# A change to a kernel

A Trainium2 kernel in raw Bass. Each change is traced through the code before it is run; then its result is given, and at the end why.

## The inputs

The reference program's inputs, by name, type and shape:

~~~text
x: float32 [3125, 128]
src: int32 [103125]
dst: int32 [103125]
edge_attr_32: float32 [103125, 32]
edge_attr_64: float32 [103125, 64]
edge_weight: float32 [103125]
L0_gnn_weight: float32 [128, 128]
L0_gnn_bias: float32 [128]
L1_gnn_rad_w0: float32 [64, 256]
L1_gnn_rad_b0: float32 [256]
L1_gnn_rad_w1: float32 [256, 128]
L1_gnn_rad_b1: float32 [128]
L1_gnn_sph_w0: float32 [32, 256]
L1_gnn_sph_b0: float32 [256]
L1_gnn_sph_w1: float32 [256, 128]
L1_gnn_sph_b1: float32 [128]
L1_gnn_wq: float32 [128, 128]
L1_gnn_wk: float32 [128, 128]
L1_gnn_wv: float32 [128, 128]
~~~

## The kernel

This version passes the check below. Parts that the changes do not touch are left out, as marked.

~~~python
from contextlib import ExitStack
import concourse.bass as bass
from concourse import mybir
P = 128
WIN = 42
PARTS = 3
DIGITS = 64
TILES = 4
GE = P * TILES
HEADS, HD = 8, 16
RAD, SPH, HID = 64, 32, 256
EPS = 1e-5
# ... lines 13 to 17 left out
CHUNK = 4
# ... lines 19 to 88 left out
def build(nc, x, x_pad, src_idx, src_e, dst_e, dst_row, dst_first, cut_e, rad_t, sph_t, w_l0, b_l0, rad_w0, rad_b0,
          rad_w1, rad_b1, sph_w0, sph_b0, sph_w1, sph_b1, wq, wk, wv, out):
    N, D = x.shape
    NB = x_pad.shape[1]
    NP = NB * P
    G = dst_row.shape[0]
    COLS = G * TILES
    WINDOWS1, WINDOWS2 = -(-NP // NARROW), -(-NP // WIN)
    QROWS = PARTS * WIN
    PAIRS = G // 2
    UNITS = (PAIRS + 1) // 2
    COLS1 = UNITS * GATHERED + 1
    DENSE = COLS - COLS1
    COUNTED = DENSE // 2
    assert DENSE % 2 == 0 and COUNTED == 9 * (UNITS - 1) // 2
    KEYS = NB * NARROW
    LEN = 2 * SPAN_BATCHES
    PRODUCTS = -(-COUNTED // (SPANS * SPAN_BATCHES))
    assert UNROLL1 == CLOSE and 2 * SPANS * SPAN_BATCHES == 9 * CLOSE and PRODUCTS == (UNITS - 2) // CLOSE + 1
    MLPS2 = G - UNITS
    LAST_SPANS = -(-(COUNTED - (PRODUCTS - 1) * SPANS * SPAN_BATCHES) // SPAN_BATCHES)
    DEG_COLS = 18
    DEG_STEPS = -(-COLS // DEG_COLS)
    assert (DEG_STEPS - FIRST - LAST) % UNROLL == 0
    CHUNKS = -(-NB // CHUNK)
    XS_DVE = 0, NB * 3 // 10, NB * 6 // 10
    XS_ACT = NB * 6 // 10, NB * 8 // 10, NB
    HI = NP // DIGITS
    with ExitStack() as ctx:
        def sb(name, shape, dt=F32):
            return ctx.enter_context(nc.sbuf_tensor(name, shape, dt))
        def shared(name, shape, dt):
            with nc.sbuf_tensor(name, shape, dt) as tile:
                return tile
        def sem(name):
            return ctx.enter_context(nc.semaphore(name))
        def sems(name, k):
            return [sem(f"{name}{i}") for i in range(k)]
        relrow_d = nc.dram_tensor("relrow_d", (G, GE), BF16).ap()
        xs_d = nc.dram_tensor("xs_d", (NP, D), F32).ap()
        kv_d = nc.dram_tensor("kv_d", (NP, 2 * D), F32).ap()
        w_d = nc.dram_tensor("w_d", (PAIRS * P, TILES * D), F32).ap()
        q_d = nc.dram_tensor("q_d", (NP + WIN, PARTS, D), BF16).ap()
        acc = sb("acc", [P, NP + WIDE])
        nodes = sb("nodes", [P, NB, D])
        rounded = shared("rounded", [P, RING2 * TILES * 2 * D], F32R)
        arena = sb("arena", [P, RING2 * TILES * 2 * D])
        spare = shared("spare", [P, SPANS * NB * WIDE], F32)
        count = sb("count", [P, SPANS * NB * WIDE], F32R)
        xs_hi = shared("xs_hi", [P, NB, D], F32R)
        late = sb("late", [P, 3 * 2 * GE + GE + 64])
        idx = sb("idx", [P, 4, 2 * TILES], I32)
        onehot = sb("onehot", [P, 2, 2 * TILES + 2, WIN])
        qwin = sb("qwin", [P, 2, D], BF16)
        xraw = sb("xraw", [RAD, 3, 2, GE])
        xsplit = sb("xsplit", [P, 2, 2, GE], F32R)
        hid = sb("hid", [P, 2, 4, GE])
        w_sb = sb("w_sb", [P, 2, TILES * D])
        red = sb("red", [P, 2, TILES, HEADS])
        alpha = sb("alpha", [P, TILES, HEADS])
        rel0 = sb("rel0", [P, COLS])
        rel1 = sb("rel1", [P, COLS1])
        rel = sb("rel", [P, COLS])
        cut = sb("cut", [P, COLS])
        relrow0 = sb("relrow0", [PAIRS, 2, GE])
        relrow = sb("relrow", [PAIRS, 2, GE], BF16)
        base_f = sb("base_f", [P, PAIRS])
        base_i = sb("base_i", [1, PAIRS], I32)
        base1_f = sb("base1_f", [P, UNITS])
        base1_i = sb("base1_i", [1, UNITS], I32)
        off = sb("off", [P, 1])
        passes_i = sb("passes_i", [1, 2], I32)
        spread = sb("spread", [P, 8])
        tile_f = sb("tile_f", [P, DENSE])
        coff = sb("coff", [P, DENSE])
        coff_i = sb("coff_i", [1, DENSE // 2], I32)
        span_f = sb("span_f", [1, PRODUCTS * SPANS])
        span_i = sb("span_i", [1, PRODUCTS * SPANS], I32)
        near = sb("near", [P, DENSE])
        hi8 = sb("hi8", [P, DENSE])
        key = sb("key", [P, DENSE])
        low_f = sb("low_f", [P, DENSE])
        iota_key = sb("iota_key", [P, KEYS], BF16)
        low_hot = sb("low_hot", [P, 2 * HOTS, LO], BF16)
        key_hot = sb("key_hot", [P, 2 * HOTS, KEYS], BF16)
        iota_win = sb("iota_win", [P, WIN])
        iota_part = sb("iota_part", [P, 1])
        iota_row = sb("iota_row", [1, WIN, PARTS])
        ident = sb("ident", [P, P])
        ones = sb("ones", [P, P])
        small = sb("small", [P, 16])
        dinv = sb("dinv", [P, NB])
        deg = sb("deg", [P, NB])
        deg_odd = sb("deg_odd", [P, NB])
        w_l0_sb = sb("w_l0_sb", [P, D])
        b_l0_sb = sb("b_l0_sb", [P, D])
        wqkv = sb("wqkv", [P, 3 * D])
        w0_raw = sb("w0_raw", [P, 2, HID])
        w0_hi = sb("w0_hi", [P, 2, HID], F32R)
        w0_lo = sb("w0_lo", [P, 2, HID], F32R)
        b0 = sb("b0", [P, 4])
        w1 = sb("w1", [P, 4, D])
        b1_rows = sb("b1_rows", [2, D])
        table = sb("table", [P, 1])
        b1_full = sb("b1_full", [P, D])
        stats = sb("stats", [P, NB, 6])
        shift = sb("shift", [P, NB])
        meanvar = sb("meanvar", [P, NB, 2])
        rstd = sb("rstd", [P, NB])
        dst_f = sb("dst_f", [P, COLS])
        def part(tile, at, n):
            return tile[:, at:at + n], at + n
        def part_bf(tile, at, n):
            return tile[:, at:at + n // 2].bitcast(BF16), at + n // 2
        def part_i(tile, at, n):
            return tile[:, at:at + n].bitcast(I32), at + n
        prod, to = part(late, 0, 2 * TILES * D)
        prod = prod.rearrange("p (k f) -> p k f", k=2)
        msg, to = part(late, to, 2 * TILES * D)
        msg = msg.rearrange("p (k t f) -> p k t f", k=2, t=TILES)
        relrow_sb, to = part_bf(late, to, 4 * GE)
        relrow_sb = relrow_sb.rearrange("p (k e) -> p k e", k=4)
        onehot_t, to = part_bf(late, to, 2 * GE)
        onehot_t = onehot_t.rearrange("p (k e) -> p k e", k=2)
        dst_ei, to = part_i(late, 0, COLS)
        tile_i, to = part_i(late, to, COLS)
        dst_rowi, to = part_i(late, to, 2 * GE)
        dst_rowi = dst_rowi[0:PAIRS, :].rearrange("p (k e) -> p k e", k=2)
        base_bi, to = part_i(late, to, PAIRS)
        gath1 = [part(arena, at, 2 * TILES * D)[0]
                 for at in (0, 2 * TILES * D, 2 * (RING2 - 1) * TILES * D, 2 * (RING2 - 2) * TILES * D)]
        xs_sb, to = part(arena, 4 * TILES * D, NB * D)
        xs_sb = xs_sb.rearrange("p (b f) -> p b f", b=NB)
        check, to = part(arena, to, COLS + 2 * DENSE)
        src_i, to = part_i(arena, to, COLS)
        dig_i, _ = part_i(arena, 0, 2 * COLS)
        dig_i = dig_i.rearrange("p (k e) -> p k e", k=2)
        hi_hot, to = part_bf(arena, 0, 4 * HI * DEG_COLS)
        hi_hot = hi_hot.rearrange("p (k t a) -> p k t a", k=4, t=DEG_COLS)
        lo_hot, to = part_bf(arena, 4 * TILES * D, 4 * DIGITS * DEG_COLS)
        lo_hot = lo_hot.rearrange("p (k t a) -> p k t a", k=4, t=DEG_COLS)
        digits = hid[:, :, :, :].rearrange("p a b c -> p (a b c)")
        half_i, _ = part_i(digits, 2 * DEG_STEPS * DEG_COLS, 2 * DENSE)
        half_i = half_i.rearrange("p (k e) -> p k e", k=2)
        dig, to = part_bf(digits, 0, 4 * DEG_STEPS * DEG_COLS)
        dig = dig.rearrange("p (j c k) -> p j c k", j=2, k=2)
        gath2 = arena[:, :].rearrange("p (k f) -> p k f", k=RING2)
        counts = count[:, :].rearrange("p (k h w) -> p k h w", k=SPANS, h=NB)
        q_rest = prod
        q_parts, to = part_bf(spare, 0, 4 * 3 * CHUNK * D)
        xs_lo = rounded[:, 4 * TILES * D:4 * TILES * D + NB * D].rearrange("p (b f) -> p b f", b=NB)
        q_parts = q_parts.rearrange("p (k t f) -> p k t f", k=4, t=3)
        kv_out = arena[:, 0:4 * CHUNK * 2 * D].rearrange("p (c b f) -> p c b f", c=4, b=CHUNK)
        def blocks(c):
            return range(CHUNK * c, min(NB, CHUNK * (c + 1)))
        bank = [ctx.enter_context(nc.psum_tensor(f"bank{i}", [P, 512], F32)) for i in range(8)]
        hid_ps = bank[0:3]
        w1_ps, w2_ps = bank[4:5], bank[3:5]
        count_ps = bank[3], bank[5], bank[6]
        sum1_ps = bank[7][:, 0:WIN]
        span_ps = bank[7][:, 3 * WIN:3 * WIN + SPANS * WIDE]
        q_ps = bank[5:7]
        sum2_ps = bank[7][:, 0:WIN]
        s_dst = sem("s_dst")
        s_dig = sem("s_dig")
        s_src = sem("s_src")
        s_wts = sem("s_wts")
        s_const = sem("s_const")
        s_part = sem("s_part")
        s_whi = sem("s_whi")
        s_cast = sem("s_cast")
        s_table = sem("s_table")
        s_split = sem("s_split")
        s_biased = sem("s_biased")
        s_pre = sem("s_pre")
        s_set = sem("s_set")
        s_viol = sem("s_viol")
        s_hot = sem("s_hot")
        s_degmm = sem("s_degmm")
        s_degp = sem("s_degp")
        s_xsa = sem("s_xsa")
        s_xs = sem("s_xs")
        s_bias = sem("s_bias")
        s_biasc = sem("s_biasc")
        s_pass1 = sem("s_pass1")
        s_fill = sem("s_fill")
        s_batch = sem("s_batch")
        s_count = sem("s_count")
        s_add = sem("s_add")
        s_span = sem("s_span")
        s_wide = sem("s_wide")
        s_zero = sem("s_zero")
        s_ready = sem("s_ready")
        s_sent = sem("s_sent")
        s_ahead = sem("s_ahead")
        s_tile = sem("s_tile")
        s_idx1 = sems("s_idx1_", 4)
        s_gath1 = sems("s_gath1_", 2 * RING1)
        s_hot1 = sem("s_hot1")
        s_sum1 = sem("s_sum1")
        s_acc1 = sem("s_acc1")
        s_conv = sem("s_conv")
        s_row = sem("s_row")
        s_bn = sem("s_bn")
        s_mv = sem("s_mv")
        s_var = sem("s_var")
        s_std = sem("s_std")
        s_inv = sem("s_inv")
        s_shift = sem("s_shift")
        s_norm = sem("s_norm")
        s_tr = sem("s_tr")
        s_trc = sem("s_trc")
        s_projq = sem("s_projq")
        s_hi = sem("s_hi")
        s_rest = sem("s_rest")
        s_mid = sem("s_mid")
        s_lo = sem("s_lo")
# ... lines 306 to 327 left out
        s_red = sem("s_red")
        s_al = sem("s_al")
        s_msg = sem("s_msg")
# ... lines 331 to 342 left out
        def chunks_in(slot, k):
            return len(range(slot, CHUNKS, k))
# ... lines 345 to 379 left out
        def _(sp):
# ... lines 381 to 400 left out
            sp.dma_start(nodes[:, :, :], x_pad).then_inc(s_wts, 16)
# ... lines 402 to 498 left out
            for c in range(CHUNKS):
                n, rows = len(blocks(c)), slice(blocks(c)[0] * P, (blocks(c)[-1] + 1) * P)
                sp.wait_ge(s_projc, blocks(c)[-1] // 2 + 1)
                sp.dma_start(kv_d[rows, :].rearrange("(b p) f -> p b f", p=P),
                             kv_out[:, c % 4, 0:n, :]).then_inc(s_kvt[c % 4], 16)
            for c in range(CHUNKS):
                n, rows = len(blocks(c)), slice(blocks(c)[0] * P, (blocks(c)[-1] + 1) * P)
# ... lines 506 to 563 left out
            for c in range(CHUNKS):
                sp.wait_ge(s_fnorm, blocks(c)[-1] + 1)
                full = [b for b in blocks(c) if (b + 1) * P <= N]
                if full:
                    sp.dma_start(out[full[0] * P:(full[-1] + 1) * P, :].rearrange("(b p) f -> p b f", p=P),
                                 nodes[:, full[0]:full[-1] + 1, :]).then_inc(s_out, 16)
            if N % P:
                sp.dma_start(out[N // P * P:N, :], nodes[0:N % P, N // P, :]).then_inc(s_out, 16)
            sp.wait_ge(s_out, 16 * (-(-(N // P) // CHUNK) + (1 if N % P else 0)))
        @block.gpsimd
        def _(pool):
# ... lines 575 to 599 left out
            step(pool.tensor_scalar(mid_row, base_f[:, :], (WIN - 1) / 2, None, ALU.add))
            v = step(pool.tensor_scalar(mid_row1, base1_f[:, :], (WIN - 1) / 2, None, ALU.add))
# ... lines 602 to 613 left out
            v = step(pool.tensor_scalar(mid_tile, tile_f[:, :], (NARROW - 1) / 2, None, ALU.add))
# ... lines 615 to 627 left out
            assert v == SET.coff, v
            step(pool.tensor_copy(span_f[0:1, 0:whole], spans(tile_f)[0:1, :, 0]))
            v = step(pool.tensor_copy(span_f[0:1, whole:PRODUCTS * SPANS],
                                      tile_f[0:1, rest:rest + 1].to_broadcast([1, PRODUCTS * SPANS - whole])))
            assert v == SET.spans, v
            pool.wait_ge(s_whi, 1)
            v = step(pool.tensor_tensor(w0_lo[:, :, :], w0_raw[:, :, :], w0_hi[:, :, :].bitcast(F32), ALU.subtract))
            step_wait(v)
            for j in (1, 3):
                own = slice(j * SPH, (j + 1) * SPH)
                v = step(pool.tensor_tensor(w0_hi[own, 1, :], w0_raw[own, 1, :], w0_hi[own, 1, :].bitcast(F32), ALU.subtract))
            assert v == SET.w0, v
            step_wait(v)
            pool.wait_ge(s_pre, PRE.passes)
            n_pass1 = passes(pool, 1)
            pool.wait_ge(s_xs, 64)
            def gather(pair, j, s_idx, s_gath, gath, table, width):
                k = pair.sub(2, j, 2 * pair.total).slot(len(s_gath))
                pool.sem_inc(s_go, 1)
                for t in range(TILES):
                    pool.indirect_dma_start(gath[:, k, t * width:(t + 1) * width], None, table,
                                            bass.IndirectOffsetOnAxis(ap=idx[:, pair.slot(4), j * TILES + t:j * TILES + t + 1], axis=0)
                                            ).then_inc(s_gath[k], 16)
            def sweep1(s):
                pool.wait_ge(s_idx1[s.slot(4)], s.round(4) * 16 + 16)
                if not s.before(RING1):
                    pool.wait_ge(s_sum1, (s - RING1).tick + 1)
                elif not s.before(2):
                    pool.wait_ge(s_pass1, s.p * PASS1 + PASS1)
                pool.sem_inc(s_go, 1)
                for t in range(tiles1(s)):
                    pool.indirect_dma_start(gath1[s.slot(RING1)][:, t * D:(t + 1) * D], None, xs_d,
                                            bass.IndirectOffsetOnAxis(ap=idx[:, s.slot(4), t:t + 1], axis=0)
                                            ).then_inc(s_gath1[2 * s.slot(RING1) + t // TILES], 16)
            def sweep2(s):
                for pair in pairs2(s):
                    pool.wait_ge(s_idx2[pair.slot(4)], pair.round(4) * 16 + 16)
                    for j in range(2):
                        group = pair.sub(2, j, G)
                        if not group.before(RING2):
                            pool.wait_ge(s_msg, (group - RING2).tick + 1)
                        gather(pair, j, s_idx2, s_gath2, gath2, kv_d, 2 * D)
            def start_over(s_gath, done, s_again):
                pool.sem_inc(s_go, 1)
                pool.inc_swdge_sem(s_gath, done, mode="sub")
                pool.sem_inc(s_again, 1)
            with pool.Fori(0, n_pass1) as p:
                steps1(pool, sweep1, p)
                pool.wait_ge(s_acc1, p * UNITS + UNITS)
                start_over(s_gath1, [16 * (TILES - j) * len(range(b, UNITS, RING1)) + (16 if j and b == (UNITS - 1) % RING1 else 0)
                                     for b in range(RING1) for j in range(2)], s_again[0])
            for c in range(CHUNKS):
                own = nodes[:, blocks(c)[0]:blocks(c)[-1] + 1, :]
                pool.tensor_tensor(own, own, b_l0_sb[:, :].unsqueeze(1).to_broadcast([P, len(blocks(c)), D]),
                                   ALU.add).then_inc(s_biased, 1)
            n_pass2 = passes(pool, 2)
            for j in range(4):
                pool.wait_ge(s_kvt[j], 16 * chunks_in(j, 4))
            with pool.Fori(0, n_pass2) as p:
                steps2(pool, sweep2, p)
                pool.wait_ge(s_acc2, p * PAIRS + PAIRS)
                start_over(s_gath2, [16 * TILES * ((G + RING2 - 1 - j) // RING2) for j in range(RING2)], s_again[1])
        @block.scalar
        def _(act):
            act.wait_ge(s_pre, PRE.digits)
            act.activation(dig[:, 1, 0:COLS, :], dig_i[:, 1, :].unsqueeze(2).to_broadcast([P, COLS, 2]),
                           ACT.Copy).then_inc(s_dig, 1)
            act.wait_ge(s_dst, 48)
            act.activation(base_f[:, :], base_bi[:, :], ACT.Copy).then_inc(s_cast, 1)
            act.activation(base1_f[:, :], tile_i[:, 0:UNITS * GATHERED].rearrange("p (k t) -> p k t", t=GATHERED)[:, :, 0],
                           ACT.Copy).then_inc(s_cast, 1)
            act.activation(dst_f[:, :], dst_ei[:, :], ACT.Copy).then_inc(s_cast, 1)
            act.activation(tile_f[:, :].rearrange("p (k t) -> p k t", t=2),
                           tile_i[:, COLS1:COLS].rearrange("p (k t) -> p k t", t=2)[:, :, 0:1].to_broadcast([P, COUNTED, 2]),
                           ACT.Copy).then_inc(s_cast, 1)
            act.wait_ge(s_tile, 16)
            act.activation(relrow0[:, :, :], dst_rowi[:, :, :], ACT.Copy).then_inc(s_cast, 1)
            act.wait_ge(s_wts, WEIGHTS)
            act.activation(w0_hi[:, :, :], w0_raw[:, :, :], ACT.Copy).then_inc(s_whi, 1)
            act.activation(wqkv[:, 0:D], wqkv[:, 0:D], ACT.Copy, scale=1.0 / (HD ** 0.5 * AVG_NEIGHBORS)).then_inc(s_whi, 1)
            act.wait_ge(s_const, 6)
            act.activation(count[:, :], ones[:, 0:1].to_broadcast([P, SPANS * NB * WIDE]), ACT.Copy, scale=0.0).then_inc(s_fill, 1)
            act.activation(acc[:, :], ones[:, 0:1].to_broadcast([P, NP + WIDE]), ACT.Copy, scale=0.0).then_inc(s_fill, 1)
            act.wait_ge(s_pre, PRE.deg)
            act.activation(dinv[:, :], dinv[:, :], ACT.Sqrt).then_inc(s_degp, 1)
            act.activation(table[:, :], b0[:, 0:1], ACT.Silu).then_inc(s_table, 1)
            act.wait_ge(s_pre, PRE.dinv)
            for b in range(XS_ACT[0], NB):
                act.activation(xs_sb[:, b, :], nodes[:, b, :], ACT.Copy, scale=dinv[:, b:b + 1]).then_inc(s_xsa, 1)
            xs_rows = xs_d.rearrange("(b p) f -> p b f", p=P)
            for j in range(2):
                act.wait_ge(s_pre, PRE.xs + j)
                act.dma_start(xs_rows[:, XS_DVE[j]:XS_DVE[j + 1], :],
                              xs_sb[:, XS_DVE[j]:XS_DVE[j + 1], :]).then_inc(s_xs, 16)
                act.wait_ge(s_xsa, XS_ACT[j + 1] - XS_ACT[0])
                act.dma_start(xs_rows[:, XS_ACT[j]:XS_ACT[j + 1], :],
                              xs_sb[:, XS_ACT[j]:XS_ACT[j + 1], :]).then_inc(s_xs, 16)
            act.wait_ge(s_pre, PRE.xs + 1)
            act.wait_ge(s_xsa, NB - XS_ACT[0])
            act.wait_ge(s_cast, CAST.rows)
            act.activation(xs_hi[:, :, :], xs_sb, ACT.Copy).then_inc(s_table, 1)
            act.wait_ge(s_bias, 1)
            act.activation(b1_full[:, :], bank[4][:, 0:D], ACT.Copy).then_inc(s_biasc, 1)
            act.wait_ge(s_pre, PRE.half)
            act.activation(low_f[:, :], half_i[:, 0, :], ACT.Copy).then_inc(s_cast, 1)
            act.activation(hi8[:, :], half_i[:, 1, :], ACT.Copy, scale=float(NARROW)).then_inc(s_cast, 1)
            act.wait_ge(s_cast, CAST.all)
            act.wait_ge(s_biasc, 1)
            act.wait_ge(s_pre, PRE.passes)
            n_pass1 = passes(act, 1)
# ... lines 738 to 765 left out
                    clear_counts(product(s))
                act.wait_ge(mlp1.s_w, s.tick + 1)
                if not s.before(2):
                    act.wait_ge(s_wstore[s.slot(2)], ((s - 2).round(2) + 1) * 16)
                act.activation(w_sb[:, s.slot(2), :], w1_ps[0][:, :], ACT.Copy).then_inc(s_wcopy, 1)
                if not s.is_last():
                    act.wait_ge(s_wcopy, s.tick + 1)
                    seed_bias(w1_ps[0][:, :], mlp1)
                else:
                    clear_counts(product(s))
            def clear_counts(k):
                act.wait_ge(s_span, k.tick + 1)
                for j in range(spans_in(k)):
                    act.activation(counts[:, j, :, :], counts[:, j, :, :].bitcast(F32), ACT.Copy,
                                   scale=0.0).then_inc(s_zero, 1 + SPANS - spans_in(k) if j == 0 else 1)
            act.sem_inc(s_ready, 1)
            with act.Fori(0, n_pass1) as p:
                act.wait_ge(s_sent, p + 1)
                steps1(act, sweep1, p)
                act.wait_ge(s_zero, (p * PRODUCTS + PRODUCTS) * SPANS)
                act.wait_ge(s_wcopy, p * UNITS + UNITS)
                act.sem_inc(s_ready, 1)
            def root(c, s_var, s_std):
                act.wait_ge(s_var, c + 1)
                r = rstd[:, blocks(c)[0]:blocks(c)[-1] + 1]
                act.activation(r, r, ACT.Sqrt).then_inc(s_std, 1)
            def scaled(c, row, s_shift, s_norm):
                act.wait_ge(s_shift, c + 1)
                for b in blocks(c):
                    act.activation(nodes[:, b, :], row(b), ACT.Identity, bias=shift[:, b:b + 1],
                                   scale=rstd[:, b:b + 1]).then_inc(s_norm, 1)
            def copy_transposes(c):
                act.wait_ge(s_tr, c + 1)
                cols = slice(0, len(blocks(c)) * P)
                own = slice(blocks(c)[0] * P, (blocks(c)[-1] + 1) * P)
                act.activation(acc[:, own], bank[2 + c % 2][:, cols], ACT.Copy).then_inc(s_trc, 1)
            def q_hi(c):
                cols = slice(0, len(blocks(c)) * D)
                act.wait_ge(s_projq, c + 1)
                if c >= 4:
                    act.wait_ge(s_qt[c % 4], 48 * (c // 4) + (48 if c % 4 == 1 else 0))
                act.activation(q_parts[:, c % 4, 0, cols], bank[4 + c % 2][:, cols], ACT.Copy).then_inc(s_hi, 1)
            def q_mid(c):
                cols = slice(0, len(blocks(c)) * D)
                act.wait_ge(s_rest, c + 1)
                act.activation(q_parts[:, c % 4, 1, cols], q_rest[:, c % 2, cols], ACT.Copy).then_inc(s_mid, 1)
            def copy_kv(c):
                if c >= 4:
                    act.wait_ge(s_kvt[c % 4], c // 4 * 16)
                for b in blocks(c)[::2]:
                    n = min(2, NB - b)
                    act.wait_ge(s_proj, b + n)
                    act.activation(kv_out[:, c % 4, b % CHUNK:b % CHUNK + n, :].rearrange("p b f -> p (b f)"),
                                   bank[6 + b // 2 % 2][:, 0:n * 2 * D], ACT.Copy).then_inc(s_projc, 1)
            def layer0_row(b):
                return nodes[:, b, :]
            def layer1_row(b):
                return bank[b // CHUNK][:, b % CHUNK * P:(b % CHUNK + 1) * P]
            root(0, s_var, s_std)
            root(1, s_var, s_std)
            scaled(0, layer0_row, s_shift, s_norm)
            for c in range(CHUNKS + 1):
                if c < CHUNKS:
                    copy_transposes(c)
                if c + 1 < CHUNKS:
                    scaled(c + 1, layer0_row, s_shift, s_norm)
                if c >= 1:
                    copy_kv(c - 1)
                if c + 2 < CHUNKS:
                    root(c + 2, s_var, s_std)
            for c in range(CHUNKS + 1):
                if c < CHUNKS:
                    q_hi(c)
                if c >= 1:
                    q_mid(c - 1)
            def sweep2(s):
                first = s.sub(4, 0, G)
                for j, m in enumerate(mlps2(s)):
                    activate(m, mlp2)
                    if not m.before(1) and not m.is_last():
                        group = first + (j or -1)
                        act.wait_ge(s_msg, group.tick + 1)
                        seed_bias(w2_ps[(m - 1).slot(2)][:, :], mlp2)
            n_pass2 = passes(act, 2)
            with act.Fori(0, n_pass2) as p:
                steps2(act, sweep2, p)
                act.wait_ge(s_acc2, p * PAIRS + PAIRS)
            root(0, s_fvar, s_fstd)
            root(1, s_fvar, s_fstd)
            for c in range(CHUNKS):
                scaled(c, layer1_row, s_fshift, s_fnorm)
                if c + 2 < CHUNKS:
                    root(c + 2, s_fvar, s_fstd)
        @block.tensor
        def _(pe):
            b1_wide = b1_rows[:, :].unsqueeze(1).to_broadcast([2, TILES, D])
            def count_src(s):
                b = s.slot(4)
                pe.wait_ge(s_hot, s.n + 1)
                for t in range(DEG_COLS):
                    half = t % 2 * DIGITS
                    mm = pe.matmul(bank[1][half:half + DIGITS, 0:HI], lo_hot[:, b, t, :], hi_hot[:, b, t, :],
                                   start=(isinstance(s.n, int) and s.n == 0 and t < 2),
                                   stop=(isinstance(s.n, int) and s.n == DEG_STEPS - 1 and t >= DEG_COLS - 2),
                                   skip_group_check=True)
                mm.then_inc(s_degmm, 1)
            run_steps(pe, DEG_STEPS, count_src)
            pe.wait_ge(s_wts, WEIGHTS)
            pe.wait_ge(s_const, 8)
            pe.matmul(bank[4][:, :], ones[0:2, :], b1_wide, start=True, stop=True).then_inc(s_bias, 1)
            pe.wait_ge(s_pre, PRE.viol)
            pe.matmul(bank[0][:, 0:1], ones[:, :], small[:, 2:3], start=True, stop=True).then_inc(s_viol, 1)
            pe.wait_ge(s_pre, PRE.passes)
            n_pass1, n_pass2 = passes(pe, 1), passes(pe, 2)
            pe.wait_ge(s_whi, 2)
            pe.wait_ge(s_set, SET.w0)
            pe.wait_ge(s_biasc, 1)
            def layer1(s, mlp, chunks=range(4)):
                b = s.slot(2)
                if 0 in chunks:
# ... lines 886 to 914 left out
            def add_tile(rows, b, k, n):
                return pe.matmul(bank[7][:, 0:3 * WIN], rows, onehot[:, b, k:k + 3, :].rearrange("p t n -> p (t n)"),
# ... lines 917 to 983 left out
            def convolve(c):
                if c >= 2:
                    pe.wait_ge(s_row, blocks(c - 2)[-1] + 1)
                for b in blocks(c):
                    at = b % CHUNK * D
                    mm = pe.matmul(bank[c % 2][:, at:at + D], acc[:, b * P:(b + 1) * P], w_l0_sb[:, :],
                                   start=True, stop=True, skip_group_check=True)
                mm.then_inc(s_conv, 1)
            def transpose(c):
                if c >= 2:
                    pe.wait_ge(s_trc, c - 1)
                for b in blocks(c):
                    pe.wait_ge(s_norm, b + 1)
                    at = b % CHUNK * P
                    mm = pe.transpose(bank[2 + c % 2][:, at:at + P], nodes[:, b, :], ident[:, :])
                mm.then_inc(s_tr, 1)
            def project_kv(c):
                pe.wait_ge(s_trc, c + 1)
                for b in blocks(c):
# ... lines 1003 to 1005 left out
                    pe.matmul(bank[6 + b // 2 % 2][:, to:to + 2 * D], acc[:, b * P:(b + 1) * P], wqkv[:, D:3 * D],
                              start=True, stop=True, skip_group_check=True).then_inc(s_proj, 1)
            def project_q(c):
                if c >= 2:
                    pe.wait_ge(s_rest, c - 1)
                for b in blocks(c):
                    at = b % CHUNK * P
                    mm = pe.matmul(bank[4 + c % 2][:, at:at + D], acc[:, b * P:(b + 1) * P], wqkv[:, 0:D],
# ... lines 1014 to 1017 left out
            for c in range(CHUNKS):
                if c + 2 < CHUNKS:
# ... lines 1020 to 1023 left out
            project_kv(CHUNKS - 1)
            for c in range(CHUNKS):
                project_q(c)
            pe.wait_ge(s_projc, (NB + 1) // 2)
            pe.wait_ge(s_rest, CHUNKS)
# ... lines 1029 to 1091 left out
            for c in range(CHUNKS):
                for b in blocks(c):
                    at = b % CHUNK * P
                    mm = pe.transpose(bank[c][:, at:at + P], acc[:, b * P:(b + 1) * P], ident[:, :])
                mm.then_inc(s_ftr, 1)
        @block.vector
        def _(dve):
# ... lines 1099 to 1131 left out
            for own, half in ((deg, 0), (deg_odd, DIGITS)):
                by_half = bank[1][half:half + DIGITS, 0:HI].rearrange("p (b h) -> p h b", h=2)
# ... lines 1134 to 1136 left out
            v = pre(dve.tensor_tensor(deg[:, :], deg[:, :], deg_odd[:, :], ALU.add))
# ... lines 1138 to 1143 left out
            v = pre(dve.scalar_tensor_tensor(out=dinv[:, :], in0=deg[:, :], scalar=0.5, in1=dinv[:, :],
                                             op0=ALU.is_gt, op1=ALU.mult))
# ... lines 1146 to 1148 left out
            for j in range(2):
                own = slice(XS_DVE[j], XS_DVE[j + 1])
                v = pre(dve.tensor_tensor(xs_sb[:, own, :], nodes[:, own, :],
                                          dinv[:, own].unsqueeze(2).to_broadcast([P, own.stop - own.start, D]),
                                          ALU.mult))
# ... lines 1154 to 1163 left out
            v = pre(dve.scalar_tensor_tensor(out=small[:, 1:2], in0=small[:, 1:2], scalar=NARROW / 2 - 0.25,
                                             in1=small[:, 0:1], op0=ALU.is_gt, op1=ALU.add))
            pre_wait(v)
            v = pre(dve.scalar_tensor_tensor(out=small[:, 2:3], in0=small[:, 6:7], scalar=(WIDE - NARROW + 1) / 2 - 0.25,
                                             in1=small[:, 1:2], op0=ALU.is_gt, op1=ALU.add))
# ... lines 1169 to 1173 left out
            v = pre(dve.tensor_scalar(small[:, 3:4], bank[0][:, 0:1], 0.5, None, ALU.is_lt))
            pre_wait(v)
            pre(dve.tensor_scalar(passes_i[:, 0:1], small[0:1, 3:4], float(1 - WINDOWS1), float(WINDOWS1),
                                  ALU.mult, ALU.add))
            v = pre(dve.tensor_scalar(passes_i[:, 1:2], small[0:1, 3:4], float(1 - WINDOWS2), float(WINDOWS2),
                                      ALU.mult, ALU.add))
# ... lines 1180 to 1182 left out
            v1 = pre(dve.tensor_scalar(base1_f[:, :], base1_f[:, :], small[:, 3:4], None, ALU.mult))
            pre(dve.tensor_scalar(span_f[:, :], span_f[:, :], small[0:1, 3:4], None, ALU.mult))
            pre(dve.tensor_scalar(coff_i[:, :], coff[0:1, :].rearrange("p (k t) -> p k t", t=2)[:, :, 0], small[0:1, 3:4], None, ALU.mult))
            pre(dve.tensor_scalar(small[:, 5:6], small[:, 3:4], float(WIN - NARROW), float(NARROW), ALU.mult, ALU.add))
            v_t = pre(dve.tensor_scalar(tile_f[:, :], tile_f[:, :], small[:, 3:4], None, ALU.mult))
# ... lines 1188 to 1199 left out
            def start_pass1(p):
                own = slice(0, COLS1)
                dve.tensor_scalar(base1_i[:, :], base1_f[0:1, :], off[0:1, 0:1], None, ALU.add).then_inc(s_pass1, 1)
                dve.tensor_scalar(span_i[:, :], span_f[:, :], off[0:1, 0:1], None, ALU.add).then_inc(s_pass1, 1)
# ... lines 1204 to 1206 left out
                dve.tensor_scalar(check[:, own], rel[:, own], small[:, 5:6], 1024.0, ALU.is_ge, ALU.mult).then_inc(s_pass1, 1)
                dve.tensor_scalar(check[:, COLS:COLS + DENSE], key[:, :], float(NARROW - KEY0), 1024.0, ALU.is_ge, ALU.mult).then_inc(s_pass1, 1)
                dve.tensor_scalar(check[:, COLS + DENSE:COLS + 2 * DENSE], key[:, :], float(-KEY0), -1024.0, ALU.is_lt,
                                  ALU.mult).then_inc(s_pass1, 1)
                dve.tensor_scalar(off[:, :], off[:, :], float(NARROW), None, ALU.add).then_inc(s_pass1, 1)
                dve.wait_ge(s_cast, CAST.all)
                dve.tensor_tensor(key[:, :], key[:, :], hi8[:, :], ALU.add).then_inc(s_pass1, 1)
                dve.wait_ge(s_pass1, p * PASS1 + 9)
                dve.tensor_tensor(rel[:, own], rel[:, own], check[:, own], ALU.add).then_inc(s_pass1, 1)
                dve.tensor_tensor(key[:, :], key[:, :], check[:, COLS:COLS + DENSE], ALU.add).then_inc(s_pass1, 1)
                dve.wait_ge(s_pass1, p * PASS1 + 11)
                dve.tensor_tensor(key[:, :], key[:, :], check[:, COLS + DENSE:COLS + 2 * DENSE], ALU.add).then_inc(s_pass1, 1)
                dve.wait_ge(s_pass1, p * PASS1 + PASS1)
            def next_rows():
                dve.tensor_scalar(relrow[:, :, :], relrow0[:, :, :], off[0:PAIRS, 0:1], float(PARTS),
                                  ALU.subtract, ALU.mult).then_inc(s_rows, 1)
            def start_pass2(p):
                dve.tensor_scalar(base_i[:, :], base_f[0:1, :], off[0:1, 0:1], None, ALU.add).then_inc(s_pass2, 1)
                dve.tensor_scalar(rel[:, :], rel0[:, :], off[:, 0:1], None, ALU.subtract).then_inc(s_pass2, 1)
                dve.wait_ge(s_pass2, p * PASS2 + 2)
                dve.tensor_scalar(off[:, :], off[:, :], float(WIN), None, ALU.add).then_inc(s_pass2, 1)
# ... lines 1228 to 1245 left out
            def add_window(base, width, ps, s_sum, value, s_acc, tick, n=1):
                dve.wait_ge(s_sum, value)
                here = acc[:, ds(base, width)]
                dve.tensor_tensor(here, here, ps, ALU.add).then_inc(s_acc, n)
# ... lines 1250 to 1260 left out
            def add_counts(batch, offset):
# ... lines 1262 to 1268 left out
                dve.tensor_tensor(here, here.bitcast(F32), count_ps[batch.slot(3)][:, 0:KEYS].rearrange("p (h w) -> p h w", h=NB),
                                  ALU.add).then_inc(s_add, 1)
# ... lines 1271 to 1331 left out
            def rows_ahead(p):
                dve.tensor_scalar(base_f[:, :], base_f[:, :], small[:, 3:4], None, ALU.mult).then_inc(s_ahead, 1)
                dve.tensor_scalar(small[0:PAIRS, 4:5], relrow0[:, 0, 0:1], small[0:PAIRS, 3:4], None, ALU.mult).then_inc(s_ahead, 1)
# ... lines 1335 to 1337 left out
            def low_of_xs(k, n):
                dve.wait_ge(s_xs, 64)
                dve.wait_ge(s_table, 2)
                for b in range(NB * k // n, NB * (k + 1) // n):
                    last = dve.scalar_tensor_tensor(out=xs_lo[:, b, :], in0=nodes[:, b, :], scalar=dinv[:, b:b + 1],
                                                    in1=xs_hi[:, b, :].bitcast(F32), op0=ALU.mult, op1=ALU.subtract)
# ... lines 1344 to 1362 left out
            def statistics(c, row, s_row, rows_done, s_bn, s_mv):
                own, rows = blocks(c), {}
# ... lines 1365 to 1373 left out
            def variance(c, s_mv, s_var):
                own = slice(blocks(c)[0], blocks(c)[-1] + 1)
                dve.wait_ge(s_mv, own.stop)
                dve.tensor_scalar(rstd[:, own], meanvar[:, own, 1], EPS, None, ALU.add).then_inc(s_var, 1)
            def inverse(c, s_std, s_inv):
                own = slice(blocks(c)[0], blocks(c)[-1] + 1)
                dve.wait_ge(s_std, c + 1)
                dve.reciprocal(rstd[:, own], rstd[:, own]).then_inc(s_inv, 1)
            def layer0_row(b):
                if b % CHUNK == 0:
                    dve.wait_ge(s_biased, b // CHUNK + 1)
                    dve.wait_ge(s_conv, b // CHUNK + 1)
                at = b % CHUNK * D
                dve.scalar_tensor_tensor(out=nodes[:, b, :], in0=bank[b // CHUNK % 2][:, at:at + D],
                                         scalar=dinv[:, b:b + 1], in1=nodes[:, b, :],
                                         op0=ALU.mult, op1=ALU.add).then_inc(s_row, 1)
                return nodes[:, b, :]
            def scale_and_shift(c, s_std, s_inv, s_shift):
                own = slice(blocks(c)[0], blocks(c)[-1] + 1)
                inverse(c, s_std, s_inv)
                dve.wait_ge(s_inv, c + 1)
                dve.scalar_tensor_tensor(out=shift[:, own], in0=meanvar[:, own, 0], scalar=-1.0, in1=rstd[:, own],
                                         op0=ALU.mult, op1=ALU.mult).then_inc(s_shift, 1)
            def rest_of_q(c):
                cols = slice(0, len(blocks(c)) * D)
# ... lines 1399 to 1401 left out
                dve.tensor_tensor(q_rest[:, c % 2, cols], bank[4 + c % 2][:, cols], q_parts[:, c % 4, 0, cols],
                                  ALU.subtract).then_inc(s_rest, 1)
            def low_of_q(c):
                cols = slice(0, len(blocks(c)) * D)
                dve.wait_ge(s_mid, c + 1)
                dve.tensor_tensor(q_parts[:, c % 4, 2, cols], q_rest[:, c % 2, cols], q_parts[:, c % 4, 1, cols],
                                  ALU.subtract).then_inc(s_lo, 1)
            for c in range(2):
                statistics(c, layer0_row, s_row, lambda b: b + 1, s_bn, s_mv)
                variance(c, s_mv, s_var)
            scale_and_shift(0, s_std, s_inv, s_shift)
            for c in range(CHUNKS + 1):
                if c + 1 < CHUNKS:
                    scale_and_shift(c + 1, s_std, s_inv, s_shift)
                if c + 2 < CHUNKS:
                    statistics(c + 2, layer0_row, s_row, lambda b: b + 1, s_bn, s_mv)
                    variance(c + 2, s_mv, s_var)
            for c in range(CHUNKS + 1):
                if c < CHUNKS:
                    rest_of_q(c)
                if c >= 1:
                    low_of_q(c - 1)
            def pair_of(g):
                return Step(g.c // 2, max(1, g.unroll // 2), g.i, g.p, PAIRS)
            def kv(g):
                return gath2[:, g.slot(RING2), :].rearrange("p (t c f) -> p t c f", t=TILES, c=2)
            def one_hot_t(g):
                pair, j = pair_of(g), g.slot(2)
                if j == 0:
                    dve.wait_ge(s_rr[pair.slot(2)], (pair.round(2) + 1) * 16)
                if not g.before(2):
                    dve.wait_ge(s_q, (g - 2).tick + 1)
                dve.tensor_scalar(onehot_t[0:QROWS, j, :], relrow_sb[0:QROWS, 2 * pair.slot(2) + j, :], iota_part[0:QROWS, :], None,
                                  ALU.is_equal).then_inc(s_hott, 1)
            def times_k(g):
                j = g.slot(2)
                dve.wait_ge(s_gath2[g.slot(RING2)], (g.turn(RING2) + 1) * 16 * TILES)
                dve.wait_ge(s_q, g.tick + 1)
                if not g.before(2):
                    dve.wait_ge(s_red, (g - 2).tick + 1)
                dve.tensor_tensor(prod[:, j, :].rearrange("p (t f) -> p t f", t=TILES), kv(g)[:, :, 0, :],
                                  q_ps[j][:, :].rearrange("p (t f) -> p t f", t=TILES), ALU.mult).then_inc(s_qk, 1)
            def times_w(g, s=None, m=None):
                j = g.slot(2)
                dve.wait_ge(s_qk, g.tick + 1)
                if m is None:
                    dve.wait_ge(s_wload[s.slot(2)], (s.round(2) + 1) * 16)
                    w = w_sb[:, s.slot(2), :]
                else:
                    dve.wait_ge(mlp2.s_w, m.tick + 1)
                    w = w2_ps[m.slot(2)][:, :]
                dve.tensor_tensor(prod[:, j, :], prod[:, j, :], w, ALU.mult).then_inc(s_qkw, 1)
            def head_sums(g, turn=None):
                j = g.slot(2)
                dve.wait_ge(s_qkw, (turn or g).tick + 1)
                dve.tensor_reduce(red[:, j, :, :].rearrange("p t h -> p (t h)"),
                                  prod[:, j, :].rearrange("p (h d) -> p h d", d=HD), AX.X, ALU.add).then_inc(s_red, 1)
            def factors(m):
                if m is None:
                    return alpha[:, :, :]
                return w2_ps[m.slot(2)][:, 0:TILES * HEADS].rearrange("p (t h) -> p t h", t=TILES)
            def times_cutoff(g, m=None, turn=None):
                j = g.slot(2)
                weight = cut[:, ds(g.n * TILES, TILES)].unsqueeze(2).to_broadcast([P, TILES, HEADS])
                dve.wait_ge(s_red, (turn or g).tick + 1)
                dve.tensor_tensor(factors(m), red[:, j, :, :], weight, ALU.mult).then_inc(s_al, 1)
            def message(g, m=None, turn=None):
                j = g.slot(2)
                a = factors(m).unsqueeze(3).to_broadcast([P, TILES, HEADS, HD])
                dve.wait_ge(s_al, (turn or g).tick + 1)
                if not g.before(2):
                    dve.wait_ge(s_sum2, (g - 2).tick + 1)
                dve.tensor_tensor(msg[:, j, :, :].rearrange("p t (h d) -> p t h d", d=HD),
                                  kv(g)[:, :, 1, :].rearrange("p t (h d) -> p t h d", d=HD), a,
                                  ALU.mult).then_inc(s_msg, 1)
            def add_pair(pair, base):
                if not pair.before(1):
                    dve.wait_ge(s_acc2, pair.tick)
                add_window(base, WIN, sum2_ps, s_sum2, pair.tick * 2 + 2, s_acc2, pair.tick)
            def last_step2(s):
                g, m, pairs = s.sub(4, 0, G), mlps2(s), pairs2(s)
                bases = load(base_i, s.n * 2 - 1, 2, NP - 1)
                times_w(g, s=s)
                head_sums(g, turn=g - 1)
                times_cutoff(g, turn=g - 1)
                message(g, turn=g - 1)
                dve.wait_ge(s_relrow, s.p * 16 + 16)
                next_rows()
                times_w(g - 1, m=m[0] - 1)
                head_sums(g - 1, turn=g)
                times_cutoff(g - 1, m[0] - 1, turn=g)
                message(g - 1, m[0] - 1, turn=g)
                times_k(g + 1)
                times_w(g + 1, m=m[0])
                head_sums(g + 1)
                times_cutoff(g + 1, m[0])
                message(g + 1, m[0])
                add_pair(pairs[0] - 1, bases[0])
                add_pair(pairs[0], bases[1])
            def sweep2(s):
                g, m, pairs = s.sub(4, 0, G), mlps2(s), pairs2(s)
                if s.is_last():
                    last_step2(s)
                    return
                if s.before(1):
                    split_lo(m[0], mlp2)
                    one_hot(pairs[0])
                    one_hot_t(g)
                    one_hot_t(g + 1)
                    times_k(g)
                    split_lo(m[1], mlp2)
                    one_hot_t(g + 2)
                    bases = load(base_i, 0, 1, NP - 1)
                else:
# ... lines 1516 to 1553 left out
            dve.wait_ge(s_trc, CHUNKS)
# ... lines 1555 to 1560 left out
            def layer1_row(b):
                return bank[b // CHUNK][:, b % CHUNK * P:(b % CHUNK + 1) * P]
            for c in range(CHUNKS):
# ... lines 1564 to 1567 left out
            scale_and_shift(CHUNKS - 1, s_fstd, s_finv, s_fshift)
# ... lines 1569 to 1631 left out
~~~

## The check

Each version is built for the chip and then run in the instruction-level simulator with its race detector on. The run must end, and the outputs must be finite and agree with the reference within bounds. A version can fail by a data race, a semaphore race, a deadlock, NaN or inf, wrong values, a read of memory that it has not written, or a refusal by the build. The simulator fills memory that was never written with NaN and refuses most reads of bytes that still belong to an earlier tile. The race detector takes semaphore waits and drains, with what follows from them, as order. Queue order serves between TensorE's matmuls and transposes, except in the row-tile case below; on another engine it does not order a compute instruction's write after an earlier compute instruction's read, whatever the distance. It also counts as data races, when nothing orders them, two engines on one PSUM bank and 32-partition quadrant, reads included; two matmuls from different row tiles of one tiling mode into one bank and quadrant; and two Pool instructions in which different Q7 cores both read or both write the same 16 partitions, the cores being counted from each operand's start partition. A wait on an engine's compute instruction covers its earlier compute instructions. Most reads of SBUF or PSUM bytes last written under another tensor's name are refused, padding included.

## Change 1, to the kernel above

~~~diff
--- before.py
+++ after.py
@@ -144,8 +144,6 @@
         xsplit = sb("xsplit", [P, 2, 2, GE], F32R)
         hid = sb("hid", [P, 2, 4, GE])
         w_sb = sb("w_sb", [P, 2, TILES * D])
-        red = sb("red", [P, 2, TILES, HEADS])
-        alpha = sb("alpha", [P, TILES, HEADS])
         rel0 = sb("rel0", [P, COLS])
         rel1 = sb("rel1", [P, COLS1])
         rel = sb("rel", [P, COLS])
@@ -249,6 +247,8 @@
         span_ps = bank[7][:, 3 * WIN:3 * WIN + SPANS * WIDE]
         q_ps = bank[5:7]
         sum2_ps = bank[7][:, 0:WIN]
+        red = bank[7][:, 384:384 + 2 * TILES * HEADS].rearrange("p (k t h) -> p k t h", k=2, t=TILES)
+        alpha = bank[7][:, 448:448 + TILES * HEADS].rearrange("p (t h) -> p t h", t=TILES)
         s_dst = sem("s_dst")
         s_dig = sem("s_dig")
         s_src = sem("s_src")
@@ -1458,7 +1458,7 @@
                                   prod[:, j, :].rearrange("p (h d) -> p h d", d=HD), AX.X, ALU.add).then_inc(s_red, 1)
             def factors(m):
                 if m is None:
-                    return alpha[:, :, :]
+                    return alpha
                 return w2_ps[m.slot(2)][:, 0:TILES * HEADS].rearrange("p (t h) -> p t h", t=TILES)
             def times_cutoff(g, m=None, turn=None):
                 j = g.slot(2)
~~~

### Trace

1. Hunks. Hunk 1 deletes the SBUF tensors `red` ([P, 2, 4, 8]) and `alpha` ([P, 4, 8]). Hunk 2 defines both as views of `bank[7]`: `red` at columns 384 to 447 and `alpha` at columns 448 to 479. Hunk 3 makes `factors(None)` return `alpha` itself instead of a full slice. No semaphore, wait or instruction is added or removed.

2. Space and shape. `red` holds 2 * 4 * 8 = 64 fp32 columns, which end at 448. `alpha` holds 32 and ends at 480, below the 512 of the bank. `span_ps` starts at 3 * 42 = 126; its width `SPANS * WIDE` is set in left-out lines, but it belongs to pass 1 and `red` is first written in pass 2. `sum2_ps` is 0:42 and the `add_tile` output is 0:126. No column overlap shows in pass 2. SBUF use shrinks by 96 fp32 per partition.

3. Are the new operands legal? `head_sums` reads `prod` in SBUF and writes `red` in PSUM as fp32, and VectorE may write PSUM in 4-byte dtypes. `times_cutoff` reads `red` (PSUM) and `cut` (SBUF), so it has one PSUM tensor input, and writes `alpha` or `w2_ps`. `message` reads `kv(g)` from `arena` in SBUF and one PSUM factor, and writes `msg` in SBUF. The Trainium skill's PSUM page allows at most one PSUM tensor input per VectorE instruction, and each instruction has at most one. No GpSimd or DMA access to `red` or `alpha` is printed.

4. Are the bytes written before they are read? `head_sums` writes `red[:, j]` and increments `s_red`; `times_cutoff` waits `s_red` at `(turn or g).tick + 1`. It writes `alpha` and increments `s_al`, and `message` waits `s_al`. The writers use the same tensor name, `bank7`. TensorE clearing has_written bits leaves the data alone. Values inside these columns therefore survive.

5. The bank itself now has two kinds of user in pass 2. `sum2_ps = bank[7][:, 0:WIN]` is the matmul result that `add_pair` reads after `s_sum2`. TensorE writes it for each group from that group's `msg`: `message` waits `s_sum2` at `(g - 2).tick + 1` before reusing the slot. `head_sums`, `times_cutoff` and `message` now touch bank 7 on all 128 partitions as well. Do semaphores keep these apart from the TensorE writes?

6. Take groups 4, 5 and 6 in the plain order, within one pass. `message(4)` increments `s_msg`, which lets TensorE sum group 4 into bank 7. VectorE goes on to group 5: `times_k(5)` waits `s_gath2`, `s_q` and `s_red` of group 3; `times_w(5)` waits `s_qk` and the weight; `head_sums(5)` waits only `s_qkw`. None is a wait on `s_sum2` for group 4. The same holds up to `head_sums(6)`: the wait on group 4's sum inside `message(6)`, namely `s_sum2 >= 5`, comes after `head_sums(6)` has already written bank 7.

7. The printed `last_step2` gives a case without the left-out middle body. After `message(g, turn=g - 1)` comes `wait_ge(s_relrow, ...)`, `next_rows()`, `times_w(g - 1)`, then `head_sums(g - 1, turn=g)`, which writes `red` in bank 7. That write is not preceded by a wait for the sum of the `msg` just made. Later `head_sums(g + 1)` and `times_cutoff(g + 1, m[0])` run before `add_pair`, whose `s_sum2` waits stand at the end. `message(g + 1)` waits only for an earlier group's sum.

8. Could TensorE be held in the other direction? The TensorE body of sweep 2 is left out (lines 1029 to 1091). Ordering would need a TensorE wait that covers `head_sums` and `times_cutoff` of later groups before each sum, on `s_red`, `s_al` or a later VectorE compute instruction, or VectorE waiting for the sum before the next `head_sums`. The second is absent in the printed code, and the original placement in SBUF gave no reason for the first. Disjoint columns do not help: by the Trainium skill's PSUM page a TensorE write against a VectorE read or write in one bank and quadrant collides even on disjoint columns.

9. Other places. `head_sums(g)` over the same `red` slot, and reuse of `alpha`, keep the waits they had. `add_window` reads `sum2_ps` on VectorE, the same engine as `red`, so that adds no cross-engine pair. Hunk 3 is neutral: `alpha` is a 3-D view and `.unsqueeze(3)` applies to it as before.

10. Weighing. Operand rules, initialisation and counts close. The open fault is TensorE's sum of one group into bank 7 against VectorE's `head_sums` and `times_cutoff` of the following group on the same bank and quadrants, with no semaphore between them. The detector should report this bank conflict as a data race in the first pass-2 steps, ahead of any effect on values.

Verdict before the run: it fails with a data race (chance of passing: 3 in 100).

### Result

The version failed with a data race.

~~~text
PsumBankConflict: PSUM bank conflict (core 0): PE WRITE(bank7) and the earlier DVE READ(bank7) both use PSUM bank 7, partitions 0-31, and nothing orders them: the earlier instruction is DVE instruction #1756 and engine PE is only synchronized with DVE instructions through #1752.
Prior Instruction I-14002 : DVE TensorTensor wait:S[s_red]>=R[DVE_tmp_13978] out=[dt.float32@bank3_set:[[512, 128], [1, 32]]] in=[dt.float32@bank7_set+416:[[512, 128], [1, 32]], dt.float32@cut_set+4:[[808, 128], [1, 4], [0, 8]]] op=AluOpType.mult  update:S[s_al]++1
Current Instruction I-8033 :  PE Matmult wait:S[s_msg]>=R[PE_tmp_7892] out=[dt.float32@bank7_set:[[512, 128], [1, 126]]] in=[dt.float32@onehot_set:[[840, 128], [1, 126]], dt.float32@late_set+1024:[[3648, 128], [1, 128]]] start_tensor_calc=True stop_tensor_calc=False tile_size=(128, 128) tile_position=(0, 0) 
~~~

## Why change 1 failed

Another version passed the same check. Against the failing version:

~~~diff
--- before.py
+++ after.py
@@ -144,6 +144,8 @@
         xsplit = sb("xsplit", [P, 2, 2, GE], F32R)
         hid = sb("hid", [P, 2, 4, GE])
         w_sb = sb("w_sb", [P, 2, TILES * D])
+        red = sb("red", [P, 2, TILES, HEADS])
+        alpha = sb("alpha", [P, TILES, HEADS])
         rel0 = sb("rel0", [P, COLS])
         rel1 = sb("rel1", [P, COLS1])
         rel = sb("rel", [P, COLS])
@@ -247,8 +249,6 @@
         span_ps = bank[7][:, 3 * WIN:3 * WIN + SPANS * WIDE]
         q_ps = bank[5:7]
         sum2_ps = bank[7][:, 0:WIN]
-        red = bank[7][:, 384:384 + 2 * TILES * HEADS].rearrange("p (k t h) -> p k t h", k=2, t=TILES)
-        alpha = bank[7][:, 448:448 + TILES * HEADS].rearrange("p (t h) -> p t h", t=TILES)
         s_dst = sem("s_dst")
         s_dig = sem("s_dig")
         s_src = sem("s_src")
@@ -680,6 +680,11 @@
                 own = nodes[:, blocks(c)[0]:blocks(c)[-1] + 1, :]
                 pool.tensor_tensor(own, own, b_l0_sb[:, :].unsqueeze(1).to_broadcast([P, len(blocks(c)), D]),
                                    ALU.add).then_inc(s_biased, 1)
+            for c in range(CHUNKS):
+                pool.wait_ge(s_shift, c + 1)
+                for b in blocks(c):
+                    pool.tensor_scalar(nodes[:, b, :], nodes[:, b, :], rstd[:, b:b + 1], shift[:, b:b + 1], ALU.mult,
+                                       ALU.add).then_inc(s_norm, 1)
             n_pass2 = passes(pool, 2)
             for j in range(4):
                 pool.wait_ge(s_kvt[j], 16 * chunks_in(j, 4))
@@ -817,18 +822,13 @@
                     act.wait_ge(s_proj, b + n)
                     act.activation(kv_out[:, c % 4, b % CHUNK:b % CHUNK + n, :].rearrange("p b f -> p (b f)"),
                                    bank[6 + b // 2 % 2][:, 0:n * 2 * D], ACT.Copy).then_inc(s_projc, 1)
-            def layer0_row(b):
-                return nodes[:, b, :]
             def layer1_row(b):
                 return bank[b // CHUNK][:, b % CHUNK * P:(b % CHUNK + 1) * P]
             root(0, s_var, s_std)
             root(1, s_var, s_std)
-            scaled(0, layer0_row, s_shift, s_norm)
             for c in range(CHUNKS + 1):
                 if c < CHUNKS:
                     copy_transposes(c)
-                if c + 1 < CHUNKS:
-                    scaled(c + 1, layer0_row, s_shift, s_norm)
                 if c >= 1:
                     copy_kv(c - 1)
                 if c + 2 < CHUNKS:
@@ -1458,7 +1458,7 @@
                                   prod[:, j, :].rearrange("p (h d) -> p h d", d=HD), AX.X, ALU.add).then_inc(s_red, 1)
             def factors(m):
                 if m is None:
-                    return alpha
+                    return alpha[:, :, :]
                 return w2_ps[m.slot(2)][:, 0:TILES * HEADS].rearrange("p (t h) -> p t h", t=TILES)
             def times_cutoff(g, m=None, turn=None):
                 j = g.slot(2)
~~~

`red` became columns 384 to 447 of `bank[7]`, the bank TensorE uses for `sum2_ps`. The message's DVE instruction I-14002 reads `bank7_set+416`, which is 384 + 32, so `red` slot j = 1. With `cut_set+4` that is `times_cutoff` of group 1, its result going to bank 3 (`w2_ps`). The PE instruction I-8033 waits on `s_msg` and reads `late_set+1024`, which is `msg` slot 0. It is likely the first tile of group 0's window sum, written to 126 columns of bank 7.

`message` of group 0 releases that matmul. VectorE then goes on to `head_sums` and `times_cutoff` of group 1, and neither waits on `s_sum2`. PE is ordered with DVE only through #1752, while the read is #1756. The columns are disjoint, but the stated check and the Trainium skill's PSUM page both decide by bank and 32-partition quadrant.

In the passing kernel the same lines used SBUF tensors, so these VectorE steps did not touch bank 7. The repair restores `red = sb(...)` and `alpha = sb(...)`, drops the two bank 7 views and returns `alpha[:, :, :]`. That cures the conflict. Its other hunks move the layer 0 normalisation from ScalarE to Pool and do not touch bank 7. A chip would be harmed when the two accesses overlap in time: the PSUM page reports error status 1004 and mostly wrong data for the reader. This kernel on a chip: not run.

The trace in hindsight. The forecast was right. Steps 6 and 7 decided it: after one group's `message`, VectorE reaches `head_sums` and `times_cutoff` of another group with no `s_sum2` wait. The counts hold: group 4's sum gives `s_sum2 >= 5`, and the freed space is 64 + 32 = 96 fp32.

Step 5 is too broad in saying "`head_sums`, `times_cutoff` and `message` now touch bank 7": `message` reads bank 7 only when `m is None`, otherwise `w2_ps`.

Step 6 assumed a group order whose body is left out. Steps 5 and 8 rested on left-out TensorE lines, and step 8's "gave no reason for the first" is a guess. The message settles that doubt: PE was synchronized only through #1752.

To carry over. When a scratch tensor moves from SBUF into spare columns of a PSUM bank that TensorE still writes, check that semaphores order every VectorE read and write of it against those matmuls in both directions, because disjoint columns do not separate them.
